# A change to a kernel

A Trainium2 kernel in raw Bass. Each change is traced through the code before it is run; then its result is given, and at the end why.

## The inputs

From the reference program:

~~~python
kernel_name = 'mk_gnn_resnorm_d4_gnn_r32_d251a2'
~~~

The reference program's inputs, by name, type and shape:

~~~text
x: float32 [3125, 128]
src: int32 [103125]
dst: int32 [103125]
edge_attr_13: float32 [103125, 13]
edge_type_64: int32 [103125]
edge_weight1: float32 [103125, 1]
L0_gnn_W: float32 [128, 128]
L0_gnn_att_src: float32 [4, 32]
L0_gnn_att_dst: float32 [4, 32]
L0_gnn_W_edge: float32 [13, 128]
L0_gnn_att_edge: float32 [4, 32]
L0_gnn_bias: float32 [128]
L0_gnn_ln_gamma: float32 [128]
L0_gnn_ln_beta: float32 [128]
L1_gnn_weight: float32 [8, 128, 128]
L1_gnn_w_comp: float32 [64, 8]
L1_gnn_h_bias: float32 [128]
L1_gnn_loop_weight: float32 [128, 128]
L2_gnn_Wq1: float32 [128, 128]
L2_gnn_bq1: float32 [128]
L2_gnn_Wk1: float32 [128, 128]
L2_gnn_bk1: float32 [128]
L2_gnn_Wv1: float32 [128, 128]
L2_gnn_bv1: float32 [128]
L2_gnn_Ws1: float32 [128, 128]
L2_gnn_bs1: float32 [128]
L2_gnn_Wq2: float32 [128, 128]
L2_gnn_bq2: float32 [128]
L2_gnn_Wk2: float32 [128, 128]
L2_gnn_bk2: float32 [128]
L2_gnn_Wv2: float32 [128, 128]
L2_gnn_bv2: float32 [128]
L2_gnn_Ws2: float32 [128, 128]
L2_gnn_bs2: float32 [128]
L3_gnn_W1: float32 [128, 128]
L3_gnn_b1: float32 [128]
L3_gnn_W2: float32 [128, 128]
L3_gnn_b2: float32 [128]
~~~

## The kernel

This version passes the check below. Parts that the changes do not touch are left out, as marked.

~~~python
from contextlib import ExitStack
import concourse.bass as bass
from concourse import mybir
ALU = mybir.AluOpType
ACT = mybir.ActivationFunctionType
AX = mybir.AxisListType
F32 = mybir.dt.float32
I32 = mybir.dt.int32
F16 = mybir.dt.float16
N = 3125
E = 103125
D = 128
BN = 121
NB = 26
NP = NB * BN
T = 33
CH = 128 * T
# ... lines 18 to 23 left out
SLOTS = 64
PAIRS = (BN + 1) // 2
CB = 9
BANKS = -(-PAIRS // CB)
HI = 4
HBANKS = -(-NB // HI)
NT = -(-E // 128)
GT = 13
TB = [list(range(0, 5)), list(range(5, 9)), list(range(9, 13))]
# ... lines 33 to 38 stand in the diff
        nc.clear_and_free_semaphores(own)
        nc.all_engine_barrier()
    ctx.callback(clear)
    def sem(n):
        own.append(nc.alloc_semaphore(name=name + n))
        return own[-1]
    return sem
def layernorm(nc, dve, act_sem, dve_sem, y, mean, var, tmp, count):
    inv = 1.0 / D
    nc.vector.tensor_reduce(mean[:], y[:], AX.X, ALU.add)
# ... lines 49 to 51 left out
    nc.vector.tensor_tensor(y[:], y[:], mean[:].unsqueeze(2).broadcast_to([BN, NB, D]), ALU.subtract)
# ... lines 53 to 63 left out
def build(nc, a, out):
    with ExitStack() as top:
        def keep(name, shape, dt=F32):
            return top.enter_context(nc.sbuf_tensor(name, shape, dt))
        X = keep("X", [BN, NB, D])
        RES = keep("RES", [BN, NB, 152])
        Q = keep("Q", [BN, NB, D])
        SKIP = keep("SKIP", [BN, NB, D])
        eye = keep("eye", [128, 128])
        iota = keep("iota", [128, 128])
        pidx = keep("pidx", [128, 1])
        base_t = keep("base_t", [128, SMAX])
        off_t = keep("off_t", [128, SMAX])
        neg_t = keep("neg_t", [128, SMAX])
        keep_t = keep("keep_t", [128, SMAX])
        steps_i = keep("steps_i", [1, 2 * SMAX + 2], I32)
        cnt1 = keep("cnt1", [BN, NB])
# ... lines 81 to 87 stand in the diff
        def is_wide(eng):
            return eng.value_load(wide_i[:], min_val=0, max_val=1)
        def n_pairs(eng):
            return eng.value_load(steps_i[0:1, 2 * SMAX + 1:2 * SMAX + 2], min_val=NB // 2, max_val=SMAX // 2 - 1)
# ... lines 92 to 98 stand in the diff
        gat_finish(g)
        count_neighbours(g)
        count_neighbours_any(g)
        project(g, "p1", [], tab[128], "copy")
        tile_tables(g)
        relation_tiles(g, "t1", tab[128])
        relation_pass(g, "e1", tab[128])
        relation_finish(g)
        ws = [(f"L2_gnn_W{n}1", f"L2_gnn_b{n}1") for n in "kvqs"]
        project(g, "p21", ws, tab[256], "qkv", scale=float(D // 8) ** -0.5)
        attention_pass(g, "e21", tab[256], 256, 8, False)
        transformer_finish(g, "f21", 8, last=False)
        with ExitStack() as ctx:
            g["dense"] = (ctx.enter_context(nc.sbuf_tensor("kT", [D, NP], F32)),
                          ctx.enter_context(nc.sbuf_tensor("qT", [D, NP], F32)),
                          ctx.enter_context(nc.sbuf_tensor("VAL", [BN, NB, D + 1], F32)))
# ... lines 115 to 124 stand in the diff
        sb = lambda n, s, dt=F32: ctx.enter_context(nc.sbuf_tensor(n, s, dt))
        sem = phase_semaphores(nc, ctx, "plan")
        dsti = sb("dsti", [128, PF], I32)
        below = sb("below", [128, PF])
        part = sb("part", [128, NB + 1])
        ones = sb("ones", [128, 128])
# ... lines 131 to 140 left out
        ps = ctx.enter_context(nc.psum_tensor("ps_plan", [128, 512], F32))
        ps2 = ctx.enter_context(nc.psum_tensor("ps_plan2", [128, 512], F32))
        loaded, counted, summed, ready, spread = (sem(n) for n in ("loaded", "counted", "summed", "ready", "spread"))
# ... lines 144 to 153 left out
        def _(dve):
# ... lines 155 to 162 left out
            nc.vector.memset(row[:], 0.0).then_inc(counted, 1)
            dve.wait_ge(summed, 1)
# ... lines 165 to 221 left out
        def _(pe):
            pe.wait_ge(counted, 1)
            nc.tensor.matmul(ps[0:1, 0:NB + 1], ones[:, 0:1], part[:], start=True, stop=True).then_inc(summed, 1)
            pe.wait_ge(ready, 1)
            nc.tensor.matmul(ps2[:, 0:3 * SMAX], ones[0:1, :], row[:, 3:6, :], start=True, stop=True).then_inc(spread, 1)
def project(g, name, weights, table, kind, scale=1.0, source=None):
    nc, a, X, RES, Q, SKIP, eye, cnt1 = (g[k] for k in ("nc", "a", "X", "RES", "Q", "SKIP", "eye", "cnt1"))
    source = source or X
    W = D * len(weights)
    width = table.shape[1]
    with ExitStack() as ctx:
        sb = lambda n, s, dt=F32: ctx.enter_context(nc.sbuf_tensor(name + n, s, dt))
        sem = phase_semaphores(nc, ctx, name)
        if kind == "copy":
            stored = sem("stored")
            block = ctx.enter_context(nc.Block())
            @block.sync
            def _(sp):
                sp.dma_start(table.rearrange("(b p) f -> p b f", p=BN), source[:, :, 0:D]).then_inc(stored, 16)
                sp.wait_ge(stored, 16)
# ... lines 242 to 247 left out
        tmp = sb("tmp", [BN, NB, D])
        psT = ctx.enter_context(nc.psum_tensor(name + "psT", [128, 2, 512], F32))
        psY = ctx.enter_context(nc.psum_tensor(name + "psY", [128, 2, 512], F32))
        loaded, turned, copied, made, used, stored, rooted = (
            sem(n) for n in ("loaded", "turned", "copied", "made", "used", "stored", "rooted"))
# ... lines 253 to 255 left out
        def _(sp):
# ... lines 257 to 266 left out
            sp.dma_start(table.rearrange("(b p) f -> p b f", p=BN), rows[:]).then_inc(stored, 16)
            sp.wait_ge(stored, 16)
        @block.tensor
        def _(pe):
            pe.wait_ge(loaded, 16 * n_loads)
            for b in range(NB + 1):
                if b < NB:
                    if b >= 2:
                        pe.wait_ge(copied, b - 1)
                    nc.tensor.transpose(psT[:, b % 2, 0:BN], source[:, b, 0:D], eye[0:BN, 0:BN]).then_inc(turned, 1)
                if b >= 1:
                    c = b - 1
                    pe.wait_ge(copied, c + 1)
# ... lines 280 to 283 left out
        def _(act):
            for b in range(NB):
                act.wait_ge(turned, b + 1)
                if b >= 2:
                    act.wait_ge(made, b - 1)
                nc.scalar.copy(xT[:, b % 2, :], psT[:, b % 2, 0:BN]).then_inc(copied, 1)
# ... lines 290 to 295 stand in the diff
                    nc.vector.tensor_copy(rows[:, b, 4:4 + D], psY[0:BN, b % 2, 0:D]).then_inc(used, 1)
# ... lines 297 to 302 stand in the diff
                    nc.vector.tensor_tensor(SKIP[:, b, :], psY[0:BN, b % 2, 3 * D:4 * D], bias[:, 3 * D:4 * D],
                                            ALU.add).then_inc(used, 1)
            dve.drain()
            if kind == "gat":
                h = rows[:, :, 4:4 + D]
                for i in range(2):
                    nc.vector.tensor_tensor(tmp[:], h, att[:, i:i + 1, :].broadcast_to([BN, NB, D]), ALU.mult)
                    dve.drain()
                    dst = rows[:, :, 0:4] if i == 0 else Q[:, :, 0:4]
                    nc.vector.tensor_reduce(dst, tmp[:].rearrange("p b (h c) -> p b h c", h=4), AX.X, ALU.add)
                    dve.drain()
                nc.vector.tensor_copy(SKIP[:], h)
# ... lines 315 to 319 left out
def load_edges(sp, a, buf, what, e, loaded):
    if what == "dst_p":
        w = a[what][bass.ds(e, CH + 2)]
        part = bass.AP(w.tensor, w.offset, [[T, 128], [1, T + 2]])
    elif what == "dst_all":
        part = a["dst_p"][bass.ds(e + 1, CH)].partition_broadcast(BN)
    elif what == "type_p":
        part = a[what][bass.ds(e, CH)].partition_broadcast(64)
    elif what == "attr_p":
        part = a[what][bass.ds(e, CH), :].rearrange("(p t) c -> p (t c)", p=128)
    else:
        part = a[what][bass.ds(e, CH)].rearrange("(p t) -> p t", p=128)
    sp.dma_start(buf, part).then_inc(loaded, 16)
def load_steps(sp, g, a, buffers, loaded, done):
# ... lines 334 to 338 left out
    with sp.Fori(1, g["n_steps"](sp)) as s:
        for sem, each in done:
            sp.wait_ge(sem, s * each)
        issue(s)
def attention_pass(g, name, table, width, H, gat):
    nc, a, RES, Q = (g[k] for k in ("nc", "a", "RES", "Q"))
    C = D // H
# ... lines 346 to 349 left out
    NC = D + 2 * H + 1 + extra
    QW = 4 if gat else D
    with ExitStack() as ctx:
        sb = lambda n, s, dt=F32: ctx.enter_context(nc.sbuf_tensor(name + n, s, dt))
        sem = phase_semaphores(nc, ctx, name)
        G = sb("G", [128, 2, T, GW])
# ... lines 356 to 360 left out
        O = sb("O", [128, T, BN])
# ... lines 362 to 371 left out
        TI = sb("TI", [128, 6, H])
        TS = sb("TS", [H, 6, 128])
        UV = sb("UV", [H, 2, 128])
        LR = sb("LR", [H, 2, 128])
        ST = sb("ST", [BN, NC])
        acc = sb("acc", [BN, NC])
# ... lines 378 to 386 left out
        psQ = ctx.enter_context(nc.psum_tensor(name + "psQ", [128, 3, 512], F32))
        psA = ctx.enter_context(nc.psum_tensor(name + "psA", [128, 512], F32))
        psT = ctx.enter_context(nc.psum_tensor(name + "psT", [128, 2, 512], F32))
        psB = ctx.enter_context(nc.psum_tensor(name + "psB", [128, 512], F32))
        names = ("waited", "rows_wanted", "scores_made", "edges_in", "edges_used", "slots_free", "spread_ready", "spread_free", "targets_ready", "ends_ready",
                 "ends_turned", "carry_ready", "carry_turned", "diff_ready", "weights_done", "values_ready",
                 "sums_done", "sums_free", "merge_ready", "merge_done", "pe_waited", "consts", "squared", "one_set")
        S = {n: sem(n) for n in names}
        gathered = [[sem(f"gathered{u}{b}") for b in range(NG)] for u in range(2)]
        sources_in = [sem(f"sources_in{u}") for u in range(2)]
# ... lines 397 to 399 left out
        def _(sp):
# ... lines 401 to 409 left out
            with sp.Fori(0, g["n_pairs"](sp)) as i:
                for u in range(2):
# ... lines 412 to 415 left out
                    sp.sem_inc(S["waited"], 1)
# ... lines 417 to 419 left out
                    sp.sem_inc(S["waited"], 1)
# ... lines 421 to 435 left out
        def _(pe):
            pe.sem_inc(S["slots_free"], 2 * NG)
            with pe.Fori(0, g["n_pairs"](pe)) as i:
                for u in range(2):
                    s = i * 2 + u
                    blk = pe.value_load(g["steps_i"][0:1, bass.ds(s, 1)], min_val=0, max_val=NB - 1)
                    pe.wait_ge(S["targets_ready"], s + 1)
                    onehot = OT[:].rearrange("d (p t) -> d t p", t=T)
                    if gat:
                        pe.wait_ge(S["spread_free"], s + 1)
                        for t in range(T):
                            mmi = nc.tensor.matmul(psQ[:, u, t * QW:(t + 1) * QW], onehot[:, t, :],
                                                   Q[:, bass.ds(blk, 1), 0:QW].rearrange("p a f -> p (a f)"), start=True, stop=True)
                        mmi.then_inc(S["spread_ready"], 1)
                    for b, tiles in enumerate(BATCH if not gat else ()):
                        pe.wait_ge(S["spread_free"], s * NG + b + 1)
                        for j, t in enumerate(tiles):
                            mmi = nc.tensor.matmul(psQ[:, b % 3, j * QW:(j + 1) * QW], onehot[:, t, :],
# ... lines 454 to 456 left out
                    for k in range(6):
                        mmi = nc.tensor.transpose(psT[0:H, k // 4, (k % 4) * 128:(k % 4 + 1) * 128], TI[:, k, :], g["eye"][:])
# ... lines 459 to 461 left out
                    for k in range(2):
                        mmi = nc.tensor.transpose(psB[:, k * H:(k + 1) * H], LR[:, k, :], g["eye"][0:H, 0:H])
                    mmi.then_inc(S["carry_turned"], 1)
                    pe.wait_ge(S["sums_free"], s + 1)
                    for b, tiles in enumerate(BATCH):
                        pe.wait_ge(S["values_ready"], s * NG + b + 1)
                        for t in tiles:
                            mmi = nc.tensor.matmul(psA[0:BN, 0:NC], O[:, t, :], G[:, u, t, vo:vo + NC],
# ... lines 470 to 494 left out
        def _(dve):
# ... lines 496 to 540 left out
            with dve.Fori(0, g["n_pairs"](dve)) as i:
                for u in range(2):
                    s = i * 2 + u
                    blk = dve.value_load(g["steps_i"][0:1, bass.ds(s, 1)], min_val=0, max_val=NB - 1)
# ... lines 545 to 562 left out
                    dve.sem_inc(S["scores_made"], 1)
# ... lines 564 to 594 left out
                    V.tensor_tensor(A[:], A[:], M[:], ALU.subtract).then_inc(S["diff_ready"], 1)
# ... lines 596 to 598 left out
                    for b, tiles in enumerate(BATCH):
                        t0, t1 = tiles[0], tiles[-1] + 1
                        v = G[:, u, t0:t1, vo:vo + D].rearrange("p t (h c) -> p t h c", h=H)
                        V.tensor_tensor(v, v, bc(G[:, u, t0:t1, wo:wo + H].unsqueeze(3), [128, t1 - t0, H, C]), ALU.mult).then_inc(S["values_ready"], 1)
# ... lines 603 to 607 left out
                    V.tensor_copy(acc[:], psA[0:BN, 0:NC]).then_inc(S["sums_free"], 1)
# ... lines 609 to 616 left out
                    V.tensor_tensor(mm[:, 0:2 * H].rearrange("p (k h) -> p k h", k=2), mm[:, 0:2 * H].rearrange("p (k h) -> p k h", k=2),
                                    bc(ST[:, D + H:D + 2 * H].unsqueeze(1), [BN, 2, H]), ALU.subtract).then_inc(S["merge_ready"], 1)
# ... lines 619 to 631 left out
def count_neighbours(g):
    nc, a, deg, eye, iota, counts, more_i, steps_i = (
# ... lines 634 to 637 left out
    with ExitStack() as ctx:
        sb = lambda n, s, dt=F32: ctx.enter_context(nc.sbuf_tensor("cn" + n, s, dt))
        sem = phase_semaphores(nc, ctx, "cn")
# ... lines 641 to 644 left out
        big = sb("big", [1, 4])
        start = sb("start", [BN, NB])
        startp = sb("startp", [PAIRS, NB, 2], I32)
        degp = sb("degp", [PAIRS, NB, 2])
        raw = sb("raw", [PAIRS, NB, 2, SLOTS], I32)
        lo = sb("lo", [PAIRS, NB, 2, SLOTS])
        hi = sb("hi", [PAIRS, NB, 2, SLOTS])
        valid = sb("valid", [PAIRS, NB, 2, SLOTS])
        LH = sb("LH", [128, NB, 2, PAIRS], F16)
        iol = sb("iol", [128, BN], F16)
        ioh = sb("ioh", [128, 2 * NB], F16)
# ... lines 656 to 665 stand in the diff
        @block.gpsimd
        def _(pool):
            pool.wait_ge(S["starts_known"], 1)
            src_flat = a["src_p"].rearrange("(e a) -> e a", a=1)
            for k, blocks in enumerate(groups):
                for b in blocks:
# ... lines 672 to 676 left out
        def _(dve):
# ... lines 678 to 686 left out
            V.tensor_reduce(top[:], deg[:], AX.X, ALU.max).then_inc(S["ready"], 1)
            dve.wait_ge(S["totalled"], 1)
            V.tensor_copy(cum[:, 0, :], psT[0:1, 0:NB])
            V.tensor_reduce(big[:, 0:1], psT[0:1, NB:NB + BN], AX.X, ALU.max)
            V.memset(big[:, 3:4], 0.0)
            V.tensor_scalar(cum[:, 2, :], psT[0:1, 0:NB], 0.0, None, ALU.mult)
            dr()
            V.tensor_tensor_scan(cum[:, 1, :], cum[:, 0, :], cum[:, 2, :], 0.0, ALU.add, ALU.add)
            V.tensor_scalar(big[:, 1:2], big[:, 0:1], float(SLOTS), None, ALU.is_gt)
            V.tensor_copy(big[:, 2:3], steps_i[:, 2 * SMAX:2 * SMAX + 1])
            dr()
            V.tensor_tensor(big[:, 1:2], big[:, 1:2], big[:, 2:3], ALU.mult)
# ... lines 699 to 704 stand in the diff
            for h in range(2):
                n = PAIRS - h
                V.tensor_copy(startp[0:n, :, h], psT[0:n, h * 64:h * 64 + NB])
                V.tensor_copy(degp[0:n, :, h], psT[0:n, h * 64 + NB:h * 64 + 2 * NB])
            dr()
            V.memset(top[:], 0.0).then_inc(S["starts_known"], 1)
            for k, blocks in enumerate(groups):
                b0, n = blocks[0], len(blocks)
                x, l, h, v = (q[:, b0:b0 + n] for q in (raw, lo, hi, valid))
                shape = [PAIRS, n, 2, SLOTS]
                V.tensor_tensor(v, iota[0:PAIRS, 0:SLOTS].unsqueeze(1).unsqueeze(1).broadcast_to(shape),
                                degp[:, b0:b0 + n, :].unsqueeze(3).broadcast_to(shape), ALU.is_lt)
# ... lines 717 to 719 left out
                V.tensor_scalar(h, l, -float(BN // 2), 1.0 / BN, ALU.add, ALU.mult)
# ... lines 721 to 725 left out
                V.scalar_tensor_tensor(out=l, in0=h, scalar=-float(BN), in1=l, op0=ALU.mult, op1=ALU.add)
                dr()
                V.scalar_tensor_tensor(out=l, in0=l, scalar=1.0, in1=v, op0=ALU.add, op1=ALU.mult)
                V.tensor_scalar(h[:, :, 1, :], h[:, :, 1, :], float(NB), None, ALU.add)
                dr()
                V.memset(top[:], 0.0).then_inc(S["tabled"], 1)
# ... lines 732 to 738 stand in the diff
                    dve.wait_ge(S["counted"], (i * 2 + u) * BANKS + BANKS)
                    for c, pairs in enumerate(chunks):
                        p0, n = pairs[0], len(pairs)
                        lb, hb = (LH[:, bass.ds(i * 2 + u, 1), k, p0:p0 + n].rearrange("p a n -> p (a n)") for k in range(2))
                        V.tensor_tensor(K[:, u, p0:p0 + n, :], ioh[:].unsqueeze(1).broadcast_to([128, n, 2 * NB]),
                                        hb.unsqueeze(2).broadcast_to([128, n, 2 * NB]), ALU.is_equal).then_inc(S["blocks_ready"], 1)
                        V.tensor_tensor(L[:, u, p0:p0 + n, :], iol[:].unsqueeze(1).broadcast_to([128, n, BN]),
                                        lb.unsqueeze(2).broadcast_to([128, n, BN]), ALU.is_equal).then_inc(S["places_ready"], 1)
        @block.tensor
        def _(pe):
            pe.wait_ge(S["ready"], 1)
            nc.tensor.matmul(psT[0:1, 0:NB], ones[:, 0:1], deg[:], start=True, stop=True)
            nc.tensor.matmul(psT[0:1, NB:NB + BN], top[:], eye[0:BN, 0:BN], start=True, stop=True).then_inc(S["totalled"], 1)
            pe.wait_ge(S["summed"], 1)
# ... lines 753 to 755 left out
            for h in range(2):
# ... lines 757 to 759 left out
                mmi = nc.tensor.matmul(psT[0:n, h * 64 + NB:h * 64 + 2 * NB], pick, deg[:], start=True, stop=True)
            mmi.then_inc(S["paired"], 1)
            for k, blocks in enumerate(groups):
# ... lines 763 to 765 left out
                for i, b in enumerate(blocks):
                    for h, x in enumerate((lo, hi)):
                        mmi = nc.tensor.transpose(psT[:, (2 * i + h) * PAIRS:(2 * i + h + 1) * PAIRS],
                                                  x[:, b].rearrange("p a j -> p (a j)"), eye[0:PAIRS, 0:PAIRS])
                mmi.then_inc(S["turned"], 1)
            with pe.Fori(0, NB // 2) as i:
                for u in range(2):
                    for c, pairs in enumerate(chunks):
                        k = (i * 2 + u) * BANKS + (c + 1)
                        pe.wait_ge(S["places_ready"], k)
                        pe.wait_ge(S["blocks_ready"], k)
                        pe.wait_ge(S["copied"], k)
                        for j, p in enumerate(pairs):
                            mmi = nc.tensor.matmul(ps[0:BN, c, j * 2 * NB:(j + 1) * 2 * NB], L[:, u, p, :], K[:, u, p, :],
                                                   start=True, stop=True)
                        mmi.then_inc(S["counted"], 1)
        @block.scalar
        def _(act):
            for k, blocks in enumerate(groups):
                act.wait_ge(S["turned"], k + 1)
                n = len(blocks)
                nc.scalar.copy(LH[:, blocks[0]:blocks[0] + n].rearrange("p b h n -> p (b h n)"),
# ... lines 788 to 800 stand in the diff
                for u in range(2):
                    sp.wait_ge(S["copied"], (i * 2 + u) * BANKS + 2 * BANKS)
# ... lines 803 to 810 stand in the diff
    with ExitStack() as ctx:
        sb = lambda n, s, dt=F32: ctx.enter_context(nc.sbuf_tensor("ca" + n, s, dt))
        sem = phase_semaphores(nc, ctx, "ca")
        src = sb("src", [128, T], I32)
        dst = sb("dst", [128, T], I32)
        d = sb("d", [128, T])
        out_of = sb("out_of", [128, T])
        lo = sb("lo", [128, T])
        key = sb("key", [128, T])
        keys = sb("keys", [128, NP])
# ... lines 821 to 826 stand in the diff
        def steps(eng):
            return eng.value_load(g["more_i"][:], min_val=0, max_val=SMAX)
        @block.sync
        def _(sp):
            sp.dma_start(keys[:], a["keys"].partition_broadcast(128)).then_inc(S["keys_in"], 16)
            sp.sem_inc(S["added"], 1)
            n = steps(sp)
            with sp.If(n > 0), sp.Fori(0, n) as s:
                e = sp.value_load(g["steps_i"][0:1, bass.ds(s + SMAX, 1)], min_val=0, max_val=E)
                blk = sp.value_load(g["steps_i"][0:1, bass.ds(s, 1)], min_val=0, max_val=NB - 1)
                sp.wait_ge(S["added"], s + 1)
                sp.sem_inc(S["waited"], 1)
                sp.dma_start(src[:], a["src_p"][bass.ds(e, CH)].rearrange("(p t) -> p t", p=128)).then_inc(S["edges_in"], 16)
                sp.dma_start(dst[:], a["dst_p"][bass.ds(e + 1, CH)].rearrange("(p t) -> p t", p=128)).then_inc(S["edges_in"], 16)
# ... lines 841 to 847 stand in the diff
            V = nc.vector
            dr = dve.drain
            dve.wait_ge(S["keys_in"], 16)
            V.memset(acc[:], 0.0)
            dr()
            n = steps(dve)
            with dve.If(n > 0), dve.Fori(0, n) as s:
                sc = bass.ds(s, 1)
                dve.wait_ge(S["edges_in"], s * 33 + 32)
                V.tensor_scalar(d[:], dst[:], g["base_t"][:, sc], None, ALU.subtract)
                V.tensor_copy(lo[:], src[:])
                dr()
                V.tensor_scalar(key[:], lo[:], -float(BN // 2), 1.0 / BN, ALU.add, ALU.mult)
# ... lines 861 to 871 left out
                V.scalar_tensor_tensor(out=key[:], in0=key[:], scalar=float(BN), in1=d[:], op0=ALU.mult, op1=ALU.add)
                dr()
                for t in range(T):
                    if t:
                        dve.wait_ge(S["counted"], s * T + t)
                    V.tensor_scalar(L[:], iota[:, 0:BN], lo[:, t:t + 1], None, ALU.is_equal)
                    V.tensor_scalar(K[:], keys[:], key[:, t:t + 1], None, ALU.is_equal)
                    dr()
                    V.memset(out_of[:], 0.0).then_inc(S["hot"], 1)
                dve.wait_ge(S["counted"], s * T + T)
                for k, his in enumerate(banks):
                    c = slice(his[0] * BN, (his[-1] + 1) * BN)
# ... lines 884 to 889 stand in the diff
            n = steps(pe)
            with pe.If(n > 0), pe.Fori(0, n) as s:
                for t in range(T):
                    pe.wait_ge(S["hot"], s * T + t + 1)
                    for k, his in enumerate(banks):
                        mmi = nc.tensor.matmul(ps[0:BN, k, 0:len(his) * BN], L[:], K[:, his[0] * BN:(his[-1] + 1) * BN],
# ... lines 896 to 935 stand in the diff
    with ExitStack() as ctx:
        sb = lambda n, s, dt=F32: ctx.enter_context(nc.sbuf_tensor("tt" + n, s, dt))
        sem = phase_semaphores(nc, ctx, "tt")
        dst = sb("dst", [128, NT], I32)
        first = sb("first", [128, NT], I32)
# ... lines 941 to 944 left out
        ps = ctx.enter_context(nc.psum_tensor("ttps", [128, 512], F32))
        loaded, reduced, turned = (sem(n) for n in ("loaded", "reduced", "turned"))
# ... lines 947 to 952 left out
        def _(dve):
# ... lines 954 to 961 left out
            V.tensor_reduce(top[:], w[:], AX.X, ALU.max).then_inc(reduced, 1)
# ... lines 963 to 968 left out
        def _(pe):
            pe.wait_ge(reduced, 1)
            nc.tensor.matmul(ps[0:1, 0:128], top[:], eye[:], start=True, stop=True).then_inc(turned, 1)
# ... lines 972 to 977 left out
def relation_tiles(g, name, table):
    nc, a, RES, X, iota, eye = (g[k] for k in ("nc", "a", "RES", "X", "iota", "eye"))
    NBAS = 8
    NGR = NT // GT
    with ExitStack() as ctx:
        sb = lambda n, s, dt=F32: ctx.enter_context(nc.sbuf_tensor(name + n, s, dt))
        sem = phase_semaphores(nc, ctx, name)
        G = sb("G", [128, 2, GT, D])
# ... lines 986 to 995 left out
        CO = sb("CO", [128, 2, TBMAX, WIN, NBAS])
# ... lines 997 to 1000 left out
        psW = ctx.enter_context(nc.psum_tensor(name + "psW", [128, 2, 512], F32))
        psC = ctx.enter_context(nc.psum_tensor(name + "psC", [128, 512], F32))
        psX = ctx.enter_context(nc.psum_tensor(name + "psX", [128, 2, 512], F32))
        psR = ctx.enter_context(nc.psum_tensor(name + "psR", [128, 2, 512], F32))
        S = {n: sem(n) for n in ("consts", "waited", "types_ready", "coef_made", "coef_used", "products_ready", "summed",
                                 "slots_free", "added", "x_turned", "x_copied", "rows_done", "rows_used")}
        sources_in = [sem(f"sources_in{u}") for u in range(2)]
        types_in = [sem(f"types_in{u}") for u in range(2)]
        gathered = [[sem(f"gathered{u}{b}") for b in range(len(TB))] for u in range(2)]
# ... lines 1010 to 1012 left out
        def _(sp):
# ... lines 1014 to 1018 left out
            with sp.Fori(0, NGR // 2) as i:
                for u in range(2):
                    sp.wait_ge(S["types_ready"], i * 2 + u + 1)
                    sp.wait_ge(S["slots_free"], (i * 2 + u) * NBT + NBT)
                    sp.sem_inc(S["waited"], 1)
                    sp.dma_start(idx[:, u, :], a["src_cols"][:, bass.ds((i * 2 + u) * GT, GT)]).then_inc(sources_in[u], 16)
# ... lines 1025 to 1027 left out
        def _(pool):
            with pool.Fori(0, NGR // 2) as i:
                for u in range(2):
                    pool.wait_ge(sources_in[u], i * 16 + 16)
                    for b, tiles in enumerate(TB):
                        pool.wait_ge(S["slots_free"], (i * 2 + u) * NBT + (b + 1))
                        pool.sem_inc(S["waited"], 1)
# ... lines 1035 to 1039 left out
        def _(pe):
            pe.sem_inc(S["slots_free"], 2 * NBT)
            pe.wait_ge(S["consts"], 96)
            onehot = tyo[:].rearrange("r (t p) -> r t p", p=128)
            def coefficients():
                for t in range(GT):
                    mmi = nc.tensor.matmul(psC[:, t * NBAS:(t + 1) * NBAS], onehot[:, t, :], wc[:], start=True, stop=True)
                mmi.then_inc(S["coef_made"], 1)
            pe.wait_ge(S["types_ready"], 2)
            coefficients()
            with pe.Fori(0, NGR // 2) as i:
                for u in range(2):
                    for b, tiles in enumerate(TB):
# ... lines 1053 to 1057 left out
                        for j, t in enumerate(tiles):
                            mmi = nc.tensor.matmul(psW[:, p, 0:WIN * NBAS], G[:, u, t, :],
                                                   CO[:, p, j].rearrange("p w b -> p (w b)"), start=(j == 0), stop=(t == tiles[-1]))
                        mmi.then_inc(S["summed"], 1)
# ... lines 1062 to 1145 left out
def relation_pass(g, name, table):
    nc, a, RES, X = (g[k] for k in ("nc", "a", "RES", "X"))
    NBAS = 8
    HB = NBAS // 2
    with ExitStack() as ctx:
        sb = lambda n, s, dt=F32: ctx.enter_context(nc.sbuf_tensor(name + n, s, dt))
        sem = phase_semaphores(nc, ctx, name)
        G = sb("G", [128, T, D])
# ... lines 1154 to 1161 left out
        O = sb("O", [128, T, BN])
        CO = sb("CO", [128, 4, NBAS, BN])
# ... lines 1164 to 1168 left out
        psA = ctx.enter_context(nc.psum_tensor(name + "psA", [128, 2, 512], F32))
        psC = ctx.enter_context(nc.psum_tensor(name + "psC", [128, 512], F32))
        psX = ctx.enter_context(nc.psum_tensor(name + "psX", [128, 512], F32))
        psR = ctx.enter_context(nc.psum_tensor(name + "psR", [128, 512], F32))
        S = {n: sem(n) for n in ("consts", "waited", "edges_in", "edges_used", "slots_free", "types_ready", "coef_made", "products_ready",
                                 "products_used", "sums_done", "sums_free", "block_ready", "block_turned", "block_copied", "rows_done",
                                 "rows_used")}
# ... lines 1176 to 1191 left out
                    pool.sem_inc(S["waited"], 1)
# ... lines 1193 to 1197 left out
        def _(pe):
            pe.sem_inc(S["slots_free"], NG)
            pe.wait_ge(S["consts"], 48)
            with pe.If(g["is_wide"](pe) > 0), pe.Fori(0, g["n_steps"](pe)) as s:
                pe.wait_ge(S["types_ready"], s + 1)
                onehot = tyo[:].rearrange("r (p t) -> r t p", t=T)
                for t in range(T):
                    mmi = nc.tensor.matmul(psC[:, t * NBAS:(t + 1) * NBAS], onehot[:, t, :], wc[:], start=True, stop=True)
# ... lines 1206 to 1209 left out
                for b, tiles in enumerate(BATCH):
                    pe.wait_ge(gathered[b], s * (16 * len(tiles)) + 16 * len(tiles))
                    for t in tiles:
                        pe.wait_ge(S["products_ready"], s * T + t + 1)
                        for k in range(2):
                            mmi = nc.tensor.matmul(psA[:, k, 0:HB * BN], G[:, t, :],
# ... lines 1216 to 1220 left out
                mmi = nc.tensor.matmul(psR[0:1, 0:1], wc[0:1, 0:1], wc[0:1, 0:1], start=True, stop=True)
# ... lines 1222 to 1228 left out
        def _(dve):
# ... lines 1230 to 1234 left out
            with dve.If(g["is_wide"](dve) > 0), dve.Fori(0, g["n_steps"](dve)) as s:
                blk = dve.value_load(g["steps_i"][0:1, bass.ds(s, 1)], min_val=0, max_val=NB - 1)
# ... lines 1237 to 1267 left out
def project_turned(g, name, c, source):
    nc, a, Q, SKIP, eye, dense = (g[k] for k in ("nc", "a", "Q", "SKIP", "eye", "dense"))
    kT, qT, VAL = dense
    with ExitStack() as ctx:
        sb = lambda n, s, dt=F32: ctx.enter_context(nc.sbuf_tensor(name + n, s, dt))
        sem = phase_semaphores(nc, ctx, name)
# ... lines 1274 to 1279 left out
        psZ = ctx.enter_context(nc.psum_tensor(name + "psZ", [128, 2, 512], F32))
        loaded, turned, copied, made, used = (sem(n) for n in ("loaded", "turned", "copied", "made", "used"))
# ... lines 1282 to 1292 left out
        def _(pe):
            pe.wait_ge(loaded, 128)
            for b in range(NB + 1):
# ... lines 1296 to 1299 left out
                if b >= 1:
# ... lines 1301 to 1306 left out
                    for i in range(2):
                        mmi = nc.tensor.matmul(psZ[:, u, i * BN:(i + 1) * BN], w[:, i, :], xT[:, u, :], start=True, stop=True)
# ... lines 1309 to 1331 left out
def dense_attention(g, name):
    nc, RES, eye, counts, dense = (g[k] for k in ("nc", "RES", "eye", "counts", "dense"))
# ... lines 1334 to 1337 left out
    with ExitStack() as ctx:
        sb = lambda n, s, dt=F32: ctx.enter_context(nc.sbuf_tensor(name + n, s, dt))
        sem = phase_semaphores(nc, ctx, name)
        C = sb("C", [BN, 2, NB, BN])
        Z = sb("Z", [BN, 2, NB, BN])
# ... lines 1343 to 1346 left out
        big = sb("big", [BN, 1])
        psS = ctx.enter_context(nc.psum_tensor(name + "psS", [128, HBANKS, 512], F32))
        psM = ctx.enter_context(nc.psum_tensor(name + "psM", [128, 512], F32))
        turned_top, spread_top, sums = psM[0:BN, 0:BN], psM[0:BN, BN:2 * BN], psM[0:BN, 2 * BN:2 * BN + D + 1]
        S = {n: sem(n) for n in ("consts", "waited", "masked", "scored", "scores_taken", "maxed", "max_turned", "diag_ready",
                                 "spread", "shifted", "exped", "weighted", "summed", "sums_taken")}
        counts_in = [sem(f"counts_in{u}") for u in range(2)]
# ... lines 1354 to 1367 left out
                    sp.sem_inc(S["waited"], 1)
# ... lines 1369 to 1371 left out
        def _(pe):
            def sum_values(b, u):
                for q, (h0, h1) in enumerate(parts):
                    pe.wait_ge(S["weighted"], b * NQ + (q + 1))
                    for h in range(h0, h1):
                        mmi = nc.tensor.matmul(sums, Z[:, u, h, :], VAL[:, h, :], start=(h == 0), stop=(h == NB - 1))
# ... lines 1378 to 1458 left out
        sb = lambda n, s, dt=F32: ctx.enter_context(nc.sbuf_tensor(name + n, s, dt))
        sem = phase_semaphores(nc, ctx, name)
        mean = sb("mean", [BN, NB])
        var = sb("var", [BN, NB])
        tmp = sb("tmp", [BN, NB, D])
        row = {n: sb(n, [BN, D]) for n in loads}
        sm = sb("sm", [BN, NB, 32])
        loaded, asked, rooted, stored = (sem(n) for n in ("loaded", "asked", "rooted", "stored"))
# ... lines 1467 to 1496 left out
def gat_finish(g):
    nc, X, RES, Q, SKIP, cnt1 = (g[k] for k in ("nc", "X", "RES", "Q", "SKIP", "cnt1"))
    H, C = 4, 32
    def work(dve, V, row, mean, var, tmp, sm, asked, rooted):
        dr = dve.drain
# ... lines 1502 to 1504 left out
        V.tensor_copy(g["deg"][:], RES[:, :, plain + 4])
# ... lines 1506 to 1517 left out
        V.scalar_tensor_tensor(out=al, in0=al, scalar=0.2, in1=al, op0=ALU.mult, op1=ALU.max)
# ... lines 1519 to 1556 left out
        V.scalar_tensor_tensor(out=X[:], in0=y, scalar=0.0, in1=X[:], op0=ALU.max, op1=ALU.add)
# ... lines 1558 to 1564 left out
    nc, X, RES = (g[k] for k in ("nc", "X", "RES"))
# ... lines 1566 to 1569 left out
        V.scalar_tensor_tensor(out=X[:], in0=y, scalar=0.0, in1=X[:], op0=ALU.max, op1=ALU.add)
# ... lines 1571 to 1574 left out
    nc, X, RES, SKIP = (g[k] for k in ("nc", "X", "RES", "SKIP"))
    C = D // H
# ... lines 1577 to 1594 left out
def gcn_finish(g, name, bias, out):
    nc, X, RES, SKIP, cnt1 = (g[k] for k in ("nc", "X", "RES", "SKIP", "cnt1"))
    def work(dve, V, row, mean, var, tmp, sm, asked, rooted):
        y = RES[:, :, 0:D]
        V.tensor_tensor(y, y, SKIP[:], ALU.add)
        dve.drain()
        V.tensor_tensor(y, y, cnt1[:].unsqueeze(2).broadcast_to([BN, NB, D]), ALU.mult)
        dve.drain()
        V.tensor_tensor(y, y, rows_of(row[bias]), ALU.add)
        dve.drain()
        if out is None:
            V.tensor_scalar(y, y, 0.0, None, ALU.max)
        else:
            V.tensor_tensor(X[:], X[:], y, ALU.add)
            dve.drain()
            layernorm(nc, dve, rooted, asked, X, mean, var, tmp, 1)
    finish_parts(g, name, work, (bias,), n_sqrt=0 if out is None else 1, store=None if out is None else (X, out))
# ... lines 1612 to 1649 left out
~~~

## The check

Each version is built for the chip and then run in the instruction-level simulator with its race detector on. The run must end, and the outputs must be finite and agree with the reference within bounds. A version can fail by a data race, a semaphore race, a deadlock, NaN or inf, wrong values, a read of memory that it has not written, or a refusal by the build. The simulator fills memory that was never written with NaN and refuses most reads of bytes that still belong to an earlier tile. The race detector takes semaphore waits and drains, with what follows from them, as order. Queue order serves between TensorE's matmuls and transposes, except in the row-tile case below; on another engine it does not order a compute instruction's write after an earlier compute instruction's read, whatever the distance. It also counts as data races, when nothing orders them, two engines on one PSUM bank and 32-partition quadrant, reads included; two matmuls from different row tiles of one tiling mode into one bank and quadrant; and two Pool instructions in which different Q7 cores both read or both write the same 16 partitions, the cores being counted from each operand's start partition. A wait on an engine's compute instruction covers its earlier compute instructions. Most reads of SBUF or PSUM bytes last written under another tensor's name are refused, padding included.

## Change 1, to the kernel above

~~~diff
--- before.py
+++ after.py
@@ -33,6 +33,7 @@
 TBMAX = max(len(b) for b in TB)
 WIN = 32
 ROUND = 1.5 * 2 ** 23
+BF16 = mybir.dt.bfloat16
 def phase_semaphores(nc, ctx, name):
     own = []
     def clear():
@@ -81,7 +82,9 @@
         deg = keep("deg", [BN, NB])
         more_i = keep("more_i", [1, 1], I32)
         wide_i = keep("wide_i", [1, 1], I32)
+        planes_i = keep("planes_i", [1, 1], I32)
         counts = nc.dram_tensor("counts", [NB, BN, NP], F32).ap()
+        planes = nc.dram_tensor("planes", [3 * NB, BN, NP], BF16).ap()
         tab = {w: nc.dram_tensor(f"table_{w}", [NP, w], F32).ap() for w in (132, 128, 256)}
         def n_steps(eng):
             return eng.value_load(steps_i[0:1, 2 * SMAX:2 * SMAX + 1], min_val=NB, max_val=SMAX)
@@ -92,7 +95,7 @@
         plan_steps(nc, a, X, eye, iota, pidx, base_t, off_t, neg_t, keep_t, steps_i)
         g = dict(iota_p=pidx, nc=nc, a=a, X=X, RES=RES, Q=Q, SKIP=SKIP, eye=eye, iota=iota, base_t=base_t,
                  off_t=off_t, neg_t=neg_t, keep_t=keep_t, steps_i=steps_i, n_steps=n_steps, n_pairs=n_pairs, cnt1=cnt1,
-                 deg=deg, more_i=more_i, counts=counts, wide_i=wide_i,
+                 deg=deg, more_i=more_i, counts=counts, wide_i=wide_i, planes=planes, planes_i=planes_i,
                  is_wide=is_wide)
         project(g, "p0", [("L0_gnn_W", None)], tab[132], "gat")
         attention_pass(g, "e0", tab[132], 132, 4, True)
@@ -115,10 +118,12 @@
             project_turned(g, "p22", 2, RES)
             dense_attention(g, "e22")
         transformer_finish(g, "f22", 1, last=True)
-        for c in (1, 2):
-            project(g, f"p3{c}", [(f"L3_gnn_W{c}", None)], tab[128], "gcn", source=X if c == 1 else RES)
-            dense_sum(g, f"e3{c}")
-            gcn_finish(g, f"f3{c}", f"L3_gnn_b{c}", out if c == 2 else None)
+        with ExitStack() as ctx:
+            g["HP"] = ctx.enter_context(nc.sbuf_tensor("HP", [BN, NB, 3, D], BF16))
+            for c in (1, 2):
+                project(g, f"p3{c}", [(f"L3_gnn_W{c}", None)], tab[128], "gcn", source=X if c == 1 else RES)
+                dense_sum(g, f"e3{c}")
+                gcn_finish(g, f"f3{c}", f"L3_gnn_b{c}", out if c == 2 else None)
 def plan_steps(nc, a, X, eye, iota, pidx, base_t, off_t, neg_t, keep_t, steps_i):
     PF = E // 128 + 1
     with ExitStack() as ctx:
@@ -290,6 +295,17 @@
         @block.vector
         def _(dve):
             dve.wait_ge(loaded, 16 * n_loads)
+            def split(b0, b1):
+                hp, rest = g["HP"][:, b0:b1], tmp[:, b0:b1, :]
+                nc.vector.tensor_copy(hp[:, :, 0, :], SKIP[:, b0:b1, :])
+                dve.drain()
+                nc.vector.tensor_tensor(rest, SKIP[:, b0:b1, :], hp[:, :, 0, :], ALU.subtract)
+                dve.drain()
+                nc.vector.tensor_copy(hp[:, :, 1, :], rest)
+                dve.drain()
+                nc.vector.tensor_tensor(rest, rest, hp[:, :, 1, :], ALU.subtract)
+                dve.drain()
+                nc.vector.tensor_copy(hp[:, :, 2, :], rest)
             for b in range(NB):
                 dve.wait_ge(made, b + 1)
                 if kind == "gat":
@@ -297,6 +313,9 @@
                 elif kind == "gcn":
                     nc.vector.tensor_scalar(SKIP[:, b, :], psY[0:BN, b % 2, 0:D], cnt1[:, b:b + 1], None,
                                             ALU.mult).then_inc(used, 1)
+                    if b % 4 == 3 or b == NB - 1:
+                        dve.drain()
+                        split(b - b % 4, b + 1)
                 else:
                     nc.vector.tensor_tensor(rows[:, b, :], psY[0:BN, b % 2, 0:2 * D], bias[:, 0:2 * D], ALU.add)
                     nc.vector.tensor_tensor(Q[:, b, :], psY[0:BN, b % 2, 2 * D:3 * D], bias[:, 2 * D:3 * D], ALU.add)
@@ -656,10 +675,11 @@
         L = sb("L", [128, 2, PAIRS, BN], F16)
         K = sb("K", [128, 2, PAIRS, 2 * NB], F16)
         CO = sb("CO", [BN, 2, NB, BN])
+        CP = sb("CP", [BN, 2, NB, BN], BF16)
         ps = ctx.enter_context(nc.psum_tensor("cnps", [128, BANKS, 512], F32))
         psT = ctx.enter_context(nc.psum_tensor("cnpsT", [128, 512], F32))
         S = {n: sem(n) for n in ("ready", "totalled", "summed", "started", "paired", "starts_known", "tabled", "turned", "turned_out",
-                                 "places_ready", "blocks_ready", "counted", "copied", "waited")}
+                                 "places_ready", "blocks_ready", "counted", "copied", "narrowed", "waited")}
         stored = [sem(f"stored{u}") for u in range(2)]
         fetched = [sem(f"fetched{k}") for k in range(len(groups))]
         block = ctx.enter_context(nc.Block())
@@ -699,6 +719,11 @@
             V.tensor_tensor(cum[:, 2, :], cum[:, 1, :], cum[:, 0, :], ALU.subtract).then_inc(S["summed"], 1)
             dr()
             V.tensor_copy(more_i[:], big[:, 1:2])
+            V.tensor_scalar(big[:, 3:4], big[:, 0:1], float(SLOTS), 2.0, ALU.is_gt, ALU.mult)
+            dr()
+            V.tensor_scalar(big[:, 3:4], big[:, 3:4], 1.0, None, ALU.add)
+            dr()
+            V.tensor_copy(g["planes_i"][:], big[:, 3:4])
             dve.wait_ge(S["started"], 1)
             V.tensor_copy(start[:], psT[0:BN, 256:256 + NB]).then_inc(S["ready"], 1)
             dve.wait_ge(S["paired"], 1)
@@ -732,7 +757,7 @@
             dve.sem_inc(S["counted"], 2 * BANKS)
             dve.sem_inc(S["copied"], BANKS)
             for u in range(2):
-                dve.sem_inc(stored[u], 16)
+                dve.sem_inc(stored[u], 32)
             dve.wait_ge(S["turned_out"], len(groups))
             with dve.Fori(0, NB // 2) as i:
                 for u in range(2):
@@ -788,13 +813,15 @@
                                psT[:, 0:2 * n * PAIRS]).then_inc(S["turned_out"], 1)
             with act.Fori(0, NB // 2) as i:
                 for u in range(2):
-                    act.wait_ge(stored[u], i * 16 + 16)
+                    act.wait_ge(stored[u], i * 32 + 32)
                     for c, pairs in enumerate(chunks):
                         act.wait_ge(S["counted"], (i * 2 + u) * BANKS + (2 * BANKS + c + 1))
                         d0 = 2 * pairs[0]
                         d1 = min(2 * pairs[-1] + 2, BN)
                         nc.scalar.copy(CO[:, u, :, d0:d1].rearrange("p h d -> p d h"),
                                        ps[0:BN, c, 0:(d1 - d0) * NB].rearrange("p (d h) -> p d h", h=NB)).then_inc(S["copied"], 1)
+                    act.wait_ge(S["copied"], (i * 2 + u) * BANKS + 2 * BANKS)
+                    nc.scalar.copy(CP[:, u], CO[:, u]).then_inc(S["narrowed"], 1)
         @block.sync
         def _(sp):
             with sp.Fori(0, NB // 2) as i:
@@ -803,8 +830,12 @@
                     sp.sem_inc(S["waited"], 1)
                     sp.dma_start(counts[bass.ds(i * 2 + u, 1)].rearrange("a l n -> (a l) n"),
                                  CO[:, u].rearrange("p h d -> p (h d)")).then_inc(stored[u], 16)
+                    sp.wait_ge(S["narrowed"], i * 2 + u + 1)
+                    sp.sem_inc(S["waited"], 1)
+                    sp.dma_start(g["planes"][bass.ds(i * 2 + u, 1)].rearrange("a l n -> (a l) n"),
+                                 CP[:, u].rearrange("p h d -> p (h d)")).then_inc(stored[u], 16)
             for u in range(2):
-                sp.wait_ge(stored[u], NB // 2 * 16 + 16)
+                sp.wait_ge(stored[u], NB // 2 * 32 + 32)
 def count_neighbours_any(g):
     nc, a, counts, iota = (g[k] for k in ("nc", "a", "counts", "iota"))
     banks = [list(range(h, min(h + HI, NB))) for h in range(0, NB, HI)]
@@ -821,6 +852,8 @@
         L = sb("L", [128, BN], F16)
         K = sb("K", [128, NP], F16)
         acc = sb("acc", [BN, NP])
+        rest = sb("rest", [BN, NP])
+        P = sb("P", [BN, 3, NP], BF16)
         ps = ctx.enter_context(nc.psum_tensor("caps", [128, HBANKS, 512], F32))
         S = {n: sem(n) for n in ("keys_in", "waited", "edges_in", "hot", "counted", "added", "stored")}
         block = ctx.enter_context(nc.Block())
@@ -841,7 +874,9 @@
                 sp.wait_ge(S["added"], s + 2)
                 sp.sem_inc(S["waited"], 1)
                 sp.dma_start(counts[bass.ds(blk, 1)].rearrange("a l n -> (a l) n"), acc[:]).then_inc(S["stored"], 16)
-                sp.wait_ge(S["stored"], s * 16 + 16)
+                for k in range(3):
+                    sp.dma_start(g["planes"][bass.ds(blk + k * NB, 1)].rearrange("a l n -> (a l) n"), P[:, k, :]).then_inc(S["stored"], 16)
+                sp.wait_ge(S["stored"], s * 64 + 64)
                 sp.sem_inc(S["edges_in"], 1)
         @block.vector
         def _(dve):
@@ -884,6 +919,16 @@
                     V.scalar_tensor_tensor(out=acc[:, c], in0=acc[:, c], scalar=g["keep_t"][0:BN, sc],
                                            in1=ps[0:BN, k, 0:len(his) * BN], op0=ALU.mult, op1=ALU.add)
                 dr()
+                V.tensor_copy(P[:, 0, :], acc[:])
+                dr()
+                V.tensor_tensor(rest[:], acc[:], P[:, 0, :], ALU.subtract)
+                dr()
+                V.tensor_copy(P[:, 1, :], rest[:])
+                dr()
+                V.tensor_tensor(rest[:], rest[:], P[:, 1, :], ALU.subtract)
+                dr()
+                V.tensor_copy(P[:, 2, :], rest[:])
+                dr()
                 V.memset(out_of[:], 0.0).then_inc(S["added"], 1)
         @block.tensor
         def _(pe):
@@ -896,40 +941,50 @@
                                                start=(t == 0), stop=(t == T - 1))
                     mmi.then_inc(S["counted"], 1)
 def dense_sum(g, name):
-    nc, RES, SKIP, counts = (g[k] for k in ("nc", "RES", "SKIP", "counts"))
+    nc, RES, HP, planes = (g[k] for k in ("nc", "RES", "HP", "planes"))
+    RING = NB // 2
     with ExitStack() as ctx:
         sem = phase_semaphores(nc, ctx, name)
-        C = ctx.enter_context(nc.sbuf_tensor(name + "C", [BN, 2, NB, BN], F32))
+        C = ctx.enter_context(nc.sbuf_tensor(name + "C", [BN, RING, NB, BN], BF16))
+        part = ctx.enter_context(nc.sbuf_tensor(name + "part", [BN, 2, D], F32))
         ps = ctx.enter_context(nc.psum_tensor(name + "ps", [128, 2, 512], F32))
-        S = {n: sem(n) for n in ("waited", "summed", "taken")}
-        counts_in = [sem(f"counts_in{u}") for u in range(2)]
+        S = {n: sem(n) for n in ("waited", "zeroed", "summed", "taken")}
+        counts_in = [sem(f"counts_in{u}") for u in range(RING)]
         block = ctx.enter_context(nc.Block())
+        def n_planes(eng):
+            return eng.value_load(g["planes_i"][:], min_val=1, max_val=3)
         @block.sync
         def _(sp):
-            with sp.Fori(0, NB // 2) as i:
-                for u in range(2):
-                    sp.wait_ge(S["summed"], i * 2 + u + 1)
+            with sp.Fori(0, n_planes(sp)) as k:
+                for b in range(NB):
+                    sp.wait_ge(S["summed"], k * NB + (b + 1))
                     sp.sem_inc(S["waited"], 1)
-                    sp.dma_start(C[:, u].rearrange("p h d -> p (h d)"),
-                                 counts[bass.ds(i * 2 + u, 1)].rearrange("a l n -> (a l) n")).then_inc(counts_in[u], 16)
+                    sp.dma_start(C[:, b % RING].rearrange("p h d -> p (h d)"),
+                                 planes[bass.ds(k * NB + b, 1)].rearrange("a l n -> (a l) n")).then_inc(counts_in[b % RING], 16)
         @block.tensor
         def _(pe):
-            pe.sem_inc(S["summed"], 2)
-            with pe.Fori(0, NB // 2) as i:
-                for u in range(2):
-                    pe.wait_ge(counts_in[u], i * 16 + 16)
-                    pe.wait_ge(S["taken"], i * 2 + u + 1)
+            pe.sem_inc(S["summed"], RING)
+            with pe.Fori(0, n_planes(pe)) as k:
+                for b in range(NB):
+                    pe.wait_ge(counts_in[b % RING], k * 32 + (b // RING * 16 + 16))
+                    pe.wait_ge(S["taken"], k * NB + (b + 1))
                     for h in range(NB):
-                        mmi = nc.tensor.matmul(ps[0:BN, u, 0:D], C[:, u, h, :], SKIP[:, h, :], start=(h == 0), stop=(h == NB - 1))
+                        mmi = nc.tensor.matmul(ps[0:BN, b % 2, 0:3 * D], C[:, b % RING, h, :],
+                                               HP[:, h].rearrange("p k f -> p (k f)"), start=(h == 0), stop=(h == NB - 1))
                     mmi.then_inc(S["summed"], 1)
         @block.vector
         def _(dve):
+            V = nc.vector
+            V.memset(RES[:, :, 0:D], 0.0)
+            dve.drain()
             dve.sem_inc(S["taken"], 2)
-            with dve.Fori(0, NB // 2) as i:
-                for u in range(2):
-                    dve.wait_ge(S["summed"], i * 2 + u + 3)
-                    nc.vector.tensor_copy(RES[:, bass.ds(i * 2 + u, 1), 0:D].rearrange("p a f -> p (a f)"),
-                                          ps[0:BN, u, 0:D]).then_inc(S["taken"], 1)
+            with dve.Fori(0, n_planes(dve)) as k:
+                for b in range(NB):
+                    dve.wait_ge(S["summed"], k * NB + (b + 1 + RING))
+                    V.tensor_reduce(part[:, b % 2], ps[0:BN, b % 2, 0:3 * D].rearrange("p (k f) -> p f k", k=3), AX.X,
+                                    ALU.add).then_inc(S["taken"], 1)
+                    dve.drain()
+                    V.tensor_tensor(RES[:, b, 0:D], RES[:, b, 0:D], part[:, b % 2], ALU.add)
             dve.drain()
 def tile_tables(g):
     nc, a, eye, wide_i = (g[k] for k in ("nc", "a", "eye", "wide_i"))
~~~

### Trace

1. The diff in order.
   - `BF16` is defined.
   - `planes_i` [1,1] I32 and DRAM `planes` [78, 121, 3146] bf16 are added, and both enter `g`.
   - `HP` [121,26,3,128] bf16 is held over both gcn layers.
   - `project` gets `split`, which touches `HP`, `tmp` and `SKIP`.
   - `count_neighbours` gets `CP`, the semaphore `narrowed`, `stored` in units of 32, and writes to `big[:, 3:4]` and `planes_i`.
   - `count_neighbours_any` gets `rest`, `P` and `stored` in units of 64.
   - `dense_sum` is rewritten: a 13-slot bf16 `C`, `part`, 384-column matmuls, and a dynamic loop over planes.

2. Is `planes_i` written before it is read, and with a legal value? `big[:, 0:1]` holds the largest degree, reduced before three earlier drains. The new op gives 0 or 2; after `dr()` 1.0 is added; after another `dr()` the copy writes 1 or 3. `value_load(min_val=1, max_val=3)` fits. The earlier `V.memset(big[:, 3:4], 0.0)` is separated from the new write by drains. The readers run whole phases later, after many drains on VectorE and the barrier in `clear`.

3. Could planes 1 and 2 be read unwritten? They are read only when `planes_i` is 3, that is when the largest degree exceeds 64. `more_i` is that same comparison times the step count, so `count_neighbours_any` then runs every step. `n_steps` has minimum 26 and the steps serve all blocks, each storing `planes[blk + k * NB]` for k = 0..2, highest index 25+52 = 77 of 78. With degrees at most 64, plane 0 alone holds integers up to 64, exact in bf16.

4. `stored[u]` in `count_neighbours`. DVE raises it by 32. ScalarE waits `i * 32 + 32`: 32 at i=0; 64 at i=1, reached only when both 16-counts of trip 0 are complete; 416 at i=12. SyncE finally waits 13*32+32 = 448, the full total. Could one DMA's partial counts stand in for the other's? Each wait asks for the whole sum issued so far, and the next trip's DMAs depend on ScalarE passing it, so no substitution exists. The Trainium skill's warning about two DMAs sharing a semaphore concerns a threshold below the sum in flight.

5. `CP` on ScalarE. It reads `CO[:, u]` just after seven copies on the same engine. `act.wait_ge(S["copied"], (i * 2 + u) * BANKS + 2 * BANKS)`: BANKS = 7, the initial credit is 7, so after block 0 the value is 14 and the wait asks 14; the last block, n=25, gives 189 against 175+14. The read after write is ordered. `narrowed` asks n+1 before the `CP` store. The rewrite of `CP[:, u]` one trip later follows the `stored[u]` wait, which covers that store. The concurrent `CO` DMA and ScalarE copy only read.

6. `count_neighbours_any`. The chain acc → P0 → rest → P1 → rest → P2 has a `dr()` at each link, and one before `added`. SyncE waits `added` s+2, issues four stores, then waits 64 at s=0, 128 at s=1, and only then adds 1 to `edges_in`. VectorE at s+1 needs (s+1)*33+32, which includes that 1, because only 64 DMA counts exist beside it by then and 65 are needed at s=1. Thus `P` and `acc` are not rewritten under the DMA. Two successive steps on one `blk` are also ordered in DRAM.

7. `split`. At b=3: drain, blocks 0..3. Last: b=25, `b - b % 4` = 24, range 24..26. The intermediate groups end at 7, 11, ..., 23, so all 26 blocks are covered. `SKIP` is drained before it is read; each dependent pair has a drain. The final `hp[:, :, 2, :]` copy reads `tmp` while the next group's `rest` is another slice, so no overlap. The drain after the loop completes it. Three bf16 pieces keep about 24 bits. `SKIP` stays intact for `gcn_finish`.

8. `dense_sum` semaphores, n = 26k+b. `summed` starts at 13. SyncE at n=0 asks 1, at n=12 asks 13, at n=13 asks 14, meaning block 0's matmuls are done and slot 0 is free; n=26 asks 27, meaning blocks 0..13 are done, and slot 0 was last used by 13. `counts_in` of slot 0: 16 at b=0, 32 at b=13, 48 at k=1 b=0. The two-per-plane count matches `k * 32`. With one DMA per slot outstanding there is no mixing. With three planes the last n is 77: VectorE asks 77+14 = 91 = 13+78. No cycle appears.

9. PSUM. TensorE writes bank b%2 after `taken` >= n+1; the credit is 2, so n=2 asks 3, which means the reduce of n=0 is complete. At the plane seam n=26 uses bank 0, last read at n=24, and needs 27 = 2+25, reduces 0..24. VectorE reads bank b%2 after `summed` for that n. Both engines stay on opposite banks. One group per bank is open, 384 fp32 = 1536 bytes, and `start` clears the bank once.

10. VectorE order inside that loop. The reduce writes `part[:, b % 2]`, drain, add into `RES[:, b]`. Is the add at b followed by a clash? The next reduce writes the other half; the reduce at b+2 comes after the drain of b+1. At the seam, b=0 writes half 0, last read at b=24 and drained at b=25. `RES[:, b]` is revisited after 26 drains. The opening memset is drained, and for c=2 `RES` as source has already been consumed by `project` behind a phase end.

11. Operands. Both matmul inputs are bf16, 121 partitions, fp32 output; `part` is fp32; one PSUM input per VectorE op. The strided reduce "p f k" over k gives 128 outputs. DMAs do not cast, bf16 to bf16. The stationary operand has the same layout as before, counts row block times source block h.

12. Space. Held tensors: 3*13312+15808 = 55744 bytes, plus about 3 KB small ones. The `cn` phase: 4*13312 + 6344 + 346 + 29524 + 12688 + 25168 + 12584 = 139902, in total near 200 KB against about 208 KiB, with only small tensors in the omitted lines. `dense_sum`: 81796+1024+19968 above the held 59 KB. PSUM in `cn` remains 7+1 banks. `dense_sum` has 17 semaphores; `zeroed` is merely unused.

13. No fault was found. The riskiest new access is the reuse of `C` slots and PSUM banks across the plane seam; it is closed by `sp.wait_ge(S["summed"], k * NB + (b + 1))` and `pe.wait_ge(S["taken"], k * NB + (b + 1))`. The forecast is a pass, with some residue for omitted lines and the build's own checks.

Verdict before the run: it passes the check (chance of passing: 88 in 100).

### Result

The version passed the check. It also gave the right result on a Trainium2 chip.

## Why change 1 passed

A near version failed with a data race:

~~~text
RaceCondition: Single-core race (core 0)
WRITE(e31part) without proper synchronization with prior op READ(e31part) which is DVE instruction #5801, but this WRITE is only synchronized with DVE instructions through #5800.
Prior Instruction I-10122 : DVE TensorTensor out=[dt.float32@RES_set:[[3952, 121], [1, 128]]] in=[dt.float32@RES_set:[[3952, 121], [1, 128]], dt.float32@e31part_set:[[128, 121], [1, 128]]] op=AluOpType.add 
Current Instruction I-10126 : DVE TensorReduce wait:S[e31summed]>=R[DVE_tmp_10123] out=[dt.float32@e31part_set:[[128, 121], [1, 128]]] in=[dt.float32@e31ps_set+512:[[1024, 121], [1, 128], [128, 3]]] op=AluOpType.add axis=AxisListType.X  update:S[e31taken]++1
~~~

From that version to this one:

~~~diff
--- before.py
+++ after.py
@@ -947,5 +947,5 @@
         sem = phase_semaphores(nc, ctx, name)
         C = ctx.enter_context(nc.sbuf_tensor(name + "C", [BN, RING, NB, BN], BF16))
-        part = ctx.enter_context(nc.sbuf_tensor(name + "part", [BN, D], F32))
+        part = ctx.enter_context(nc.sbuf_tensor(name + "part", [BN, 2, D], F32))
         ps = ctx.enter_context(nc.psum_tensor(name + "ps", [128, 2, 512], F32))
         S = {n: sem(n) for n in ("waited", "zeroed", "summed", "taken")}
@@ -982,8 +982,8 @@
                 for b in range(NB):
                     dve.wait_ge(S["summed"], k * NB + (b + 1 + RING))
-                    V.tensor_reduce(part[:], ps[0:BN, b % 2, 0:3 * D].rearrange("p (k f) -> p f k", k=3), AX.X,
+                    V.tensor_reduce(part[:, b % 2], ps[0:BN, b % 2, 0:3 * D].rearrange("p (k f) -> p f k", k=3), AX.X,
                                     ALU.add).then_inc(S["taken"], 1)
                     dve.drain()
-                    V.tensor_tensor(RES[:, b, 0:D], RES[:, b, 0:D], part[:], ALU.add)
+                    V.tensor_tensor(RES[:, b, 0:D], RES[:, b, 0:D], part[:, b % 2], ALU.add)
             dve.drain()
 def tile_tables(g):
~~~

The easiest place to break is the scratch `part` in `dense_sum`. Each trip reduces PSUM into it, drains, then adds it into `RES`. The drain stands before the add, so nothing orders that add's read against the next trip's reduce. `dve.wait_ge(S["summed"], ...)` waits on matmuls; these depend at most on `taken`, which the reduce raises before the add is issued.

`V.tensor_reduce(part[:, b % 2], ...)` keeps it right. The reduce at b+1 writes the other half, and the reduce at b+2 comes after the drain of b+1, which covers the add of b. Across planes, b=0 reuses half 0, read at b=24 and drained at b=25.

The near version had one `part[:]`. Its message names the pair: I-10122, the add reading `e31part`, and I-10126, the reduce writing it. The read is DVE #5801 and the write is synchronized only through #5800. The `RES` operand without offset and `e31ps_set+512` fit the add at b=0 and the reduce at b=1. The deciding rule comes from the stated check and the message: on VectorE, queue order does not order a write after an earlier read. The near version on a chip: not run.

The trace in hindsight. The forecast was right. Step 10 decided it: "The next reduce writes the other half" is exactly what the near version lacked, and "the reduce at b+2 comes after the drain of b+1" makes two halves enough. Step 13 ranked the `C` slots and PSUM banks as riskiest, while the near run shows `part` to be the delicate buffer; those slot and bank counts recount correctly (91 = 13+78, 27 = 2+25). Step 12's "only small tensors in the omitted lines" and "about 3 KB small ones" rest on left-out lines and an unprinted `SMAX`; the build settles that space doubt. Step 3's claim that the steps serve all blocks rests on the left-out plan. Its three-plane path is confirmed by no printed run, since the inputs' largest degree is not shown.

To carry over. When a VectorE loop passes a value through a scratch tile, check the write of the next trip against the last read of this one, not only the read after the write. With one drain between producer and consumer, two alternating halves let the next trip's drain order the reuse.
